# A change to a kernel

A Trainium2 kernel in raw Bass. Each change is traced through the code before it is run; then its result is given, and at the end why.

## The inputs

From the reference program:

~~~python
kernel_name = 'mk_adj_preln_d1_adj_512_c38185'
_drawn_inputs = setup_inputs
def setup_inputs(seed: int = 0):
    np.random.seed(seed)
    _w = jnp.asarray
    def _rec_inputs():
        import jax
        import jax.numpy as jnp
        _gk = jax.random.key(seed)
        x = -0.0005963 + 1.001 * jax.random.normal(jax.random.fold_in(_gk, 1), (6144, 512), jnp.float32)
        _w = (1.0 + jnp.arange(6144, dtype=jnp.float32)) ** -0.5
        _w = _w / _w.mean()
        _pij = jnp.clip(0.000651042 * _w[:, None] * _w[None, :], 0.0, 1.0)
        _a = jax.random.uniform(jax.random.fold_in(_gk, 2), (6144, 6144)) < _pij
        adj = _a.astype(jnp.int32)
        return x, adj
    x, adj = _rec_inputs()
    def _L0_gnn_setup():
        import jax, jax.numpy as jnp
        import numpy as np
        N = 6144
        IN_FEATS = 512
        OUT_FEATS = 64
        NHEADS = 8
        ALPHA = 0.2
        NEG_BIG = -9000000000000000.0
        key = jax.random.key(seed)
        k_x, k_adj, k_w, k_a1, k_a2 = jax.random.split(key, 5)
        x = jax.random.normal(k_x, (N, IN_FEATS), dtype=jnp.float32)
        adj = jax.random.randint(k_adj, (N, N), 0, 2, dtype=jnp.int32)
        gain = 1.414
        bw = gain * np.sqrt(6.0 / (IN_FEATS + OUT_FEATS))
        W = jax.random.uniform(k_w, (NHEADS, IN_FEATS, OUT_FEATS), jnp.float32, -bw, bw)
        ba = gain * np.sqrt(6.0 / (OUT_FEATS + 1))
        a1 = jax.random.uniform(k_a1, (NHEADS, OUT_FEATS), jnp.float32, -ba, ba)
        a2 = jax.random.uniform(k_a2, (NHEADS, OUT_FEATS), jnp.float32, -ba, ba)
        return {'x': x, 'adj': adj, 'W': W, 'a1': a1, 'a2': a2}
    _L0_gnn_all = _L0_gnn_setup()
    _L0_gnn_in = {k: v for k, v in _L0_gnn_all.items() if k in ('W', 'a1', 'a2', )}
    del _L0_gnn_all
    return {
        "x": x,
        "adj": adj,
        "L0_gnn_W": _L0_gnn_in["W"],
        "L0_gnn_a1": _L0_gnn_in["a1"],
        "L0_gnn_a2": _L0_gnn_in["a2"],
    }
def setup_inputs(seed=0):
    import zlib
    import numpy as np
    out = dict(_drawn_inputs(seed))
    spreads = {}
    factors = {}
    for name, (base, spread) in spreads.items():
        noise = np.random.default_rng([zlib.crc32(name.encode()), seed]).standard_normal(out[name].shape)
        drawn = base * np.exp(spread * noise) if base else spread * noise
        out[name] = jnp.asarray(drawn.astype(out[name].dtype))
    for name, factor in factors.items():
        out[name] = (out[name] * factor).astype(out[name].dtype)
    return out
~~~

## The kernel

This version passes the check below. Parts that the changes do not touch are left out, as marked.

~~~python
import concourse.bass as bass
from concourse import mybir
from contextlib import ExitStack
F32 = mybir.dt.float32
BF16 = mybir.dt.bfloat16
I32 = mybir.dt.int32
ALU = mybir.AluOpType
ACT = mybir.ActivationFunctionType
AX = mybir.AxisListType
P = 128
N = 6144
D = 512
H = 8
F = 64
HF = H * F
TILES = N // P
# ... lines 17 to 23 left out
INFO = 2 + 2 * H
GROUP = 1024
GROUPS = N // GROUP
XB = 6
EARLY = 30
HALF = N // 2
# ... lines 30 to 35 stand in the diff
    marks = sorted(marks)
    kept = [0]
    for m in marks[1:]:
        if m - kept[-1] >= narrowest:
            kept.append(m)
    return list(zip(kept[:-1], kept[1:]))
def even_shares(shares):
    marks = [max(8 * PACK * (k > 0), N * k * k // (shares * shares)) for k in range(shares + 1)]
# ... lines 44 to 46 left out
        self.tile, self.lo, self.hi, self.slots = tile, lo, hi, slots
        self.direct, self.rest = blocks
        self.segments = [s for s in segments if lo <= s[0] < hi]
        self.kind, self.place, self.first, self.last = kind, place, first, last
# ... lines 51 to 55 left out
def make_visits():
# ... lines 57 to 61 left out
    half = even_shares(16)
# ... lines 63 to 71 left out
VISITS = make_visits()
V = len(VISITS)
SLOTS = {"A": 40, "B": 24, "C": 16}
# ... lines 75 to 77 left out
LAYOUTS = {1: even_shares(16), 2: even_shares(8), 12: even_shares(4)}
# ... lines 79 to 85 left out
        self.parts, self.group, self.tile, self.kind, self.slots = parts, group, v.tile, v.kind, v.slots
        self.direct, self.rest, self.first, self.last = v.direct, v.rest, v.first, v.last
# ... lines 88 to 90 left out
        self.directs, self.rests = self.n * v.direct, self.n * v.rest
# ... lines 92 to 104 left out
UNITS = make_units()
U = len(UNITS)
GROUPED = [u for u in UNITS if u.last]
BLOCKS = max(u.blocks for u in UNITS)
# ... lines 109 to 124 left out
def segments_of(t):
    return [(lo // PACK, hi // PACK) for lo, hi in LAYOUTS[layout_of(t)]]
def buffer_of(i):
    return i % 6 if i < 2 * EARLY else (i - 2 * EARLY) % 3
def occupant(i):
    return max((k for k in range(i) if buffer_of(k) == buffer_of(i)), default=None)
def adj_landed(i):
    return 16 * sum(buffer_of(k) == buffer_of(i) for k in range(i + 1))
def steps_of(t):
    return sum(2 * (v.slots // 8) - 1 for v in VISITS if v.tile == t)
def cut_count(t):
    return sum(steps_of(s) for s in range(1, t))
# ... lines 137 to 142 left out
def load_adj(sp, sb, adj, i):
    u, t = buffer_of(i), i // 2
    if occupant(i) is not None:
        sp.wait_ge(sb["checked"], occupant(i) + 1)
        if occupant(i) < 2:
            sp.wait_ge(sb["keyed"], 1)
    sp.dma_start(sb["adj_rows"][u][:], adj[t * P:(t + 1) * P, i % 2 * HALF:(i % 2 + 1) * HALF]).then_inc(sb["adj_loaded"][u], 16)
def pack(nc, act, sb, t, half):
    i = 2 * t + half
    act.wait_ge(sb["adj_loaded"][buffer_of(i)], adj_landed(i))
    if t >= 3:
        act.wait_ge(sb["searched"], t - 2)
    if i:
        act.wait_ge(sb["checked"], i)
# ... lines 157 to 162 stand in the diff
    if n == 0 and t >= 3:
        dve.wait_ge(sb["cands_ready"], t - 2)
    ins = nc.vector.max(sb["best"][:, t % 2, 8 * n:8 * n + 8], sb["packed"][:, t % 2, lo:hi])
    if n == len(segments_of(t)) - 1:
        ins.then_inc(sb["best_found"], 1)
def search(nc, dve, sb, t, n):
    lo, hi = segments_of(t)[n]
# ... lines 170 to 172 left out
    ins = nc.vector.max_index(sb["places"][:, t % 2, 8 * n:8 * n + 8], sb["best"][:, t % 2, 8 * n:8 * n + 8], sb["packed"][:, t % 2, lo:hi])
    if n == len(segments_of(t)) - 1:
        ins.then_inc(sb["searched"], 1)
def rank(nc, dve, sb, t, n):
    cut = cut_count(t)
    for v in (v for v in VISITS if v.tile == t):
# ... lines 179 to 182 left out
        first = 8 * PACK * next(s for s, seg in enumerate(LAYOUTS[layout_of(t)]) if seg[0] == v.lo)
        part = sb["cands"][:, t % 2, first:first + 8 * PACK * len(v.segments)]
        best = sb["info" + v.kind][:, v.place, 8 * (n // 2):8 * (n // 2) + 8]
        if n:
            dve.wait_ge(sb["cut_step"], cut + n)
# ... lines 188 to 199 left out
def rise(nc, dve, sb, t):
# ... lines 201 to 203 left out
    for v, first, segments in shares_of(t):
        places = sb["places"][:, t % 2, 8 * first:8 * (first + segments)].unsqueeze(1).to_broadcast([P, PACK, 8 * segments])
        ins = nc.vector.scalar_tensor_tensor(by_byte(sb["risen"], first, segments), places, float(PACK),
                                             by_byte(sb["bases"][layout_of(t)], first, segments), ALU.mult, ALU.add)
    ins.then_inc(sb["rose"], 1)
def candidates(nc, dve, sb, t):
# ... lines 210 to 212 left out
    for v, first, segments in shares_of(t):
        found = sb["best"][:, t % 2, 8 * first:8 * (first + segments)].bitcast(mybir.dt.uint8).rearrange("p (w b) -> p b w", b=PACK)
        ins = nc.vector.scalar_tensor_tensor(by_byte(sb["cands"][:, t % 2], first, segments), found, 81.0,
                                             by_byte(sb["risen"], first, segments), ALU.is_equal, ALU.mult)
    ins.then_inc(sb["cands_ready"], 1)
def scan_step(nc, dve, sb, t, n, first):
    segments = len(segments_of(t))
    if n < segments:
        greatest(nc, dve, sb, t, n)
        if t > first and n == 0:
            rise(nc, dve, sb, t - 1)
        if t > first and n == 1:
            candidates(nc, dve, sb, t - 1)
        return
    search(nc, dve, sb, t, n - segments)
    if t > first:
        steps, n = steps_of(t - 1), n - segments
        for m in range(steps * n // segments, steps * (n + 1) // segments):
            rank(nc, dve, sb, t - 1, m)
def rank_last(nc, dve, sb, t):
    rise(nc, dve, sb, t)
    candidates(nc, dve, sb, t)
    for n in range(steps_of(t)):
        rank(nc, dve, sb, t, n)
def spread_over(costs, rounds):
    whole, done, rounds_of = sum(costs), 0.0, []
    for c in costs:
        rounds_of.append(min(rounds - 1, int((done + c / 2) / whole * rounds)))
        done += c
    return rounds_of
def scan_cost(t, n):
    segments = segments_of(t)
    lo, hi = segments[n % len(segments)]
    return 0.3 + 0.00107 * (hi - lo)
def setup(nc, sb, x, adj, W, a1, a2):
    with ExitStack() as ctx:
# ... lines 249 to 251 left out
        product_done, folded = (ctx.enter_context(nc.semaphore(n)) for n in ("product_done", "folded"))
        block = ctx.enter_context(nc.Block())
        @block.sync
        def _(sp):
            sp.dma_start(sb["x_rows"][:, 0], x[0:P]).then_inc(sb["x_loaded"][0], 16)
            sp.dma_start(a_rows[:, 0], broadcast_rows(a1)).then_inc(a_loaded, 16)
            sp.dma_start(a_rows[:, 1], broadcast_rows(a2)).then_inc(a_loaded, 16)
            for kc in range(KC):
                sp.dma_start(sb["W"][:, kc, :].rearrange("p (h f) -> p h f", h=H),
                             W[:, kc * P:(kc + 1) * P, :].rearrange("h p f -> p h f")).then_inc(w_loaded, 16)
            for u in range(1, 3):
                sp.dma_start(sb["x_rows"][:, u], x[u * P:(u + 1) * P]).then_inc(sb["x_loaded"][u], 16)
            load_adj(sp, sb, adj, 0)
            load_adj(sp, sb, adj, 1)
            for u in range(3, XB):
                sp.dma_start(sb["x_rows"][:, u], x[u * P:(u + 1) * P]).then_inc(sb["x_loaded"][u], 16)
            for i in range(2, 6):
                load_adj(sp, sb, adj, i)
        @block.gpsimd
        def _(pool):
            nc.gpsimd.memset(sb["ones"][:], 1.0).then_inc(ones_set, 1)
            pool.wait_ge(ones_set, 1)
            nc.gpsimd.affine_select(out=sb["ident"][:], in_=sb["ones"][:], compare_op=ALU.is_equal, fill=0.0,
                                    base=0, pattern=[[-1, P]], channel_multiplier=1)
            nc.gpsimd.iota(sb["digits"][:], [[1, N]], base=1, channel_multiplier=0, allow_small_or_imprecise_dtypes=True)
            for t, segments in LAYOUTS.items():
                for _, first, count in shares_of(t):
                    for b in range(PACK):
# ... lines 280 to 285 stand in the diff
                dve.wait_ge(product_done, kc + 1)
                nc.vector.tensor_reduce(sb["Wa"][:, kc, :], product[:, kc % 2].rearrange("p a h f -> p (a h) f"),
                                        AX.X, ALU.add).then_inc(folded, 1)
            dve.wait_ge(a_loaded, 32)
            for kc in range(KC):
                dve.wait_ge(w_loaded, 16 * KC)
                if kc >= 2:
                    dve.wait_ge(folded, kc - 1)
                nc.vector.tensor_tensor(product[:, kc % 2], sb["W"][:, kc, :].rearrange("p (h f) -> p h f", h=H)
                                        .unsqueeze(1).to_broadcast([P, 2, H, F]), a_rows[:], ALU.mult).then_inc(product_done, 1)
                if kc >= 1:
                    fold(kc - 1)
            fold(KC - 1)
def count_early(nc, dve, sb, crowd_done, shares, filled, counted):
    E, n = EARLY_VISITS, [0]
    used = {kind: sb["used" + kind] for kind, _, _ in EARLY_KINDS}
    degree, listed, empty, rising, in_slots, in_rows = (sb[name] for name in ("degree", "listed", "empty", "rising_col", "in_slots", "in_rows"))
    def did(ins):
        n[0] += 1
        ins.then_inc(counted, 1)
# ... lines 306 to 308 left out
    dve.wait_ge(sb["cut_step"], cut_count(EARLY))
    dve.wait_ge(sb["checked"], 2 * EARLY)
    for kind, v0, v1 in EARLY_KINDS:
        did(nc.vector.tensor_scalar(used[kind][:], sb["info" + kind][:, 0:v1 - v0, 0:SLOTS[kind]], 0.0, None, ALU.is_gt))
    did(nc.vector.tensor_reduce(in_rows[:], sb["sums"][:, 0:EARLY], AX.X, ALU.add))
# ... lines 314 to 334 left out
def project_and_scan(nc, sb, x, adj, table, out):
# ... lines 336 to 338 left out
    dve_items = [("key", g, 1.15) for g in range(GROUPS)]
# ... lines 340 to 343 left out
    dve_round = spread_over([c for _, _, c in dve_items], TILES)
    rounds_of = {t: [r for (kind, what, _), r in zip(dve_items, dve_round) if kind == "scan" and what[0] == t] for t in range(1, EARLY)}
    rounds_of[0] = [r for (kind, _, _), r in zip(dve_items, dve_round) if kind == "key"]
    scanned_in = {t: r[-1] for t, r in rounds_of.items()}
    act_items = [(t, half) for t in range(EARLY) for half in range(2)]
    act_round = [max(0, rounds_of[t][0] - 1) for t, half in act_items]
    assert all(act_round[2 * t] >= scanned_in[t - 2] for t in range(2, EARLY))
    with ExitStack() as ctx:
        def buf(name, shape, dtype=F32):
            return ctx.enter_context(nc.sbuf_tensor(name, shape, dtype))
        def psum(name, shape):
            return ctx.enter_context(nc.psum_tensor(name, shape, F32))
        def sem(name):
            return ctx.enter_context(nc.semaphore(name))
        stats = buf("stats", [P, TILES, 6])
        both, gap = buf("both", [P, TILES, 3]), buf("gap", [P, TILES, 3])
# ... lines 360 to 362 left out
        keys = buf("keys", [P, N])
        crowd = buf("crowd", [P, 2, SEGMENTS * 8])
        found = buf("found", [P, 2, SLOTS["A"]])
# ... lines 366 to 373 left out
        block = ctx.enter_context(nc.Block())
        @block.sync
        def _(sp):
            for t in range(TILES):
                if t >= 1:
                    sp.wait_ge(h_copied, t)
                    sp.dma_start(table[(t - 1) * P + 1:t * P + 1], h_rows[:, (t - 1) % HB]).then_inc(stored[(t - 1) % HB], 16)
                if t + XB < TILES:
                    sp.wait_ge(norm_done, t + 1)
                    sp.dma_start(x_rows[:, t % XB], x[(t + XB) * P:(t + XB + 1) * P]).then_inc(x_loaded[t % XB], 16)
                for i in range(6, 2 * EARLY + 3):
                    if act_round[occupant(i)] == t:
                        load_adj(sp, sb, adj, i)
                if t % 2 == 0 and 1 <= t // 2 <= len(COPIED):
                    copy_nodes(sp, sb, x, out, COPIED[t // 2 - 1])
            sp.wait_ge(h_copied, TILES)
            sp.dma_start(table[(TILES - 1) * P + 1:N + 1], h_rows[:, (TILES - 1) % HB]).then_inc(stored[(TILES - 1) % HB], 16)
            for u in range(HB):
                sp.wait_ge(stored[u], 16 * (TILES // HB))
# ... lines 393 to 406 left out
                ins = nc.vector.scalar_tensor_tensor(keys[:, cols], sb["adj_rows"][half][:, g * GROUP - half * HALF:(g + 1) * GROUP - half * HALF],
                                                     float(STEP), sb["digits"][:, cols], ALU.mult, ALU.add)
# ... lines 409 to 509 left out
                        mm = nc.tensor.transpose(psT[:, t % 2, kc], normed[:, t % 2, kc * P:(kc + 1) * P], sb["ident"][:])
# ... lines 511 to 570 left out
def plan(nc, sb, table):
    E, kinds = EARLY_VISITS, EARLY_KINDS
    with ExitStack() as ctx:
        def buf(name, shape, dtype=F32):
            return ctx.enter_context(nc.sbuf_tensor(name, shape, dtype))
        def sem(name):
            return ctx.enter_context(nc.semaphore(name))
        half, listed, in_slots, in_rows = buf("half", [P, E]), sb["listed"], sb["in_slots"], sb["in_rows"]
        most, hi_lo, ext = buf("most", [P, 2 * H]), buf("hi_lo", [H, 2]), buf("ext", [H, 2 * H])
        bound8, spread = buf("bound8", [P, 2 * H]), buf("spread", [P, H])
        raw, bound, flags = buf("raw", [P, TILES, H]), sb["bound"], sb["flags"]
# ... lines 582 to 584 left out
        psC = ctx.enter_context(nc.psum_tensor("psC2", [P, 512], F32))
        psD = ctx.enter_context(nc.psum_tensor("psD2", [P, 512], F32))
        made, step, summed, stored = sem("made"), sem("step"), sem("summed"), sem("mean_stored")
        most_ready, extremes_ready = sem("most_ready"), sem("extremes_ready")
        mean_ready = sem("mean_ready")
        block = ctx.enter_context(nc.Block())
        @block.gpsimd
        def _(pool):
            nc.gpsimd.memset(mean_row[:, 1], 0.0)
# ... lines 594 to 599 stand in the diff
            def did(ins):
                n[0] += 1
                ins.then_inc(step, 1)
            def settle():
                dve.wait_ge(step, n[0])
            did(nc.vector.tensor_reduce(most[:, 0:H], S2(sb).rearrange("p t h -> p h t"), AX.X, ALU.max))
# ... lines 606 to 612 left out
            did(nc.vector.tensor_scalar(ext[:, 0:H], sb["ident"][0:H, 0:H], hi_lo[:, 0:1], None, ALU.mult))
            did(nc.vector.tensor_scalar(ext[:, H:2 * H], sb["ident"][0:H, 0:H], hi_lo[:, 1:2], None, ALU.mult))
# ... lines 615 to 660 left out
        def _(pe):
            pe.wait_ge(made, 1)
            nc.tensor.matmul(psA[:, 0:E], sb["earlier"][:], listed[:], start=True, stop=True)
            nc.tensor.matmul(psB[:, 0:E], sb["ones"][:], listed[:], start=True, stop=True).then_inc(summed, 1)
            pe.wait_ge(most_ready, 1)
            nc.tensor.transpose(psC[0:H, 0:P], most[:, 0:H], sb["ident"][:])
            nc.tensor.transpose(psC[0:H, P:2 * P], most[:, H:2 * H], sb["ident"][:]).then_inc(summed, 1)
            pe.wait_ge(extremes_ready, 1)
            nc.tensor.matmul(psD[:, 0:2 * H], sb["ones"][0:H, :], ext[:], start=True, stop=True).then_inc(summed, 1)
            nc.tensor.matmul(psC[:, 0:HF], sb["ones"][:], sb["node_sum"][:], start=True, stop=True).then_inc(summed, 1)
        @block.sync
        def _(sp):
            sp.wait_ge(mean_ready, 1)
            sp.dma_start(table[N + 1:N + 2], mean_row[:, 0]).then_inc(stored, 16)
            sp.dma_start(table[0:1], mean_row[:, 1]).then_inc(stored, 16)
            sp.wait_ge(stored, 32)
# ... lines 677 to 689 stand in the diff
        at, places, olds = 0, [], []
        for u, w in enumerate(UNITS):
            at = at if at + w.blocks <= size else 0
            old = [k for k in range(u) if places[k] < at + w.blocks and at < places[k] + UNITS[k].blocks]
            places.append(at)
            olds.append(max(old, default=-1))
            at += w.blocks
        return places, olds
    node_at, node_old = ring(RING)
    with ExitStack() as ctx:
        def buf(name, shape, dtype=F32):
            return ctx.enter_context(nc.sbuf_tensor(name, shape, dtype))
        def psum(name, shape):
            return ctx.enter_context(nc.psum_tensor(name, shape, F32))
        def sem(name):
            return ctx.enter_context(nc.semaphore(name))
# ... lines 706 to 710 left out
        slot = buf("slot", [P, RESTS])
        chosen = buf("chosen", [P, RESTS * 40])
        column = buf("list_column", [P, AHEAD, RESTS], mybir.dt.uint32)
        nodes = buf("nodes", [P, RING, TABLE])
        to_row = buf("to_row", [P, TURNS, RESTS, P])
        score = buf("score", [P, 3, BLOCKS, H])
        recip, agg = buf("recip", [P, 2, H]), buf("agg", [P, 2, 2, HF])
        result = buf("result", [P, 4, 2, HF])
        used, degree, half, listed, empty = (buf(n, [P, LV] + more) for n, more in (
            ("late_used", [SLOTS["C"]]), ("late_degree", []), ("late_half", []), ("late_listed", []), ("late_empty", [])))
# ... lines 721 to 726 stand in the diff
        squared, owners, looked_up, facts_done = sem("squared"), sem("owners"), sem("looked_up"), sem("facts_done")
        sides_done = sem("sides_done")
        front_step, columns, added_s, leaky, shifted = sem("front_step"), sem("columns"), sem("added_s"), sem("leaky"), sem("shifted")
        turned, weights, weighted, summed = sem("turned"), sem("weights"), sem("weighted"), sem("rows_summed")
        weights_kept = sem("weights_kept")
        below_done, agg_done, grown_done = sem("below_done"), sem("agg_done"), sem("grown_done")
# ... lines 733 to 738 stand in the diff
        def out_written(g):
            return 16 * sum(lies_in_output(v) == lies_in_output(GROUPED[g]) for v in GROUPED[g % 4:g + 1:4])
        owned = [sum(w.n for w in UNITS[:u]) for u in range(U + 1)]
        def landed(u):
            return 16 * sum(w.blocks for w in UNITS[u % AHEAD:u + 1:AHEAD])
        def looked(array, w, more=INFO):
            width = w.slots + more
            return array[:, 0:w.rests * width].rearrange("p (q c) -> p q c", c=width)
# ... lines 747 to 756 left out
        def _(pool):
            nc.gpsimd.iota(edge_no[:], [[1, longest * P]], base=0, channel_multiplier=0, allow_small_or_imprecise_dtypes=True).then_inc(made, 1)
            nc.gpsimd.iota(list_no[:], [[P, longest]], base=0, channel_multiplier=1, allow_small_or_imprecise_dtypes=True).then_inc(made, 1)
# ... lines 760 to 792 left out
        def _(sp):
            for u in range(U):
                for i in range(2 * EARLY + 3, 2 * TILES):
                    if max(0, act_round[i - 3 - 2 * EARLY]) == u:
                        load_adj(sp, sb, adj, i)
            for k in range(4):
                sp.wait_ge(stored[k], 16 * sum(not lies_in_output(w) for w in GROUPED[k::4]))
                sp.wait_ge(laid[k], 16 * sum(lies_in_output(w) for w in GROUPED[k::4]))
        @block.scalar
        def _(act):
            def square(u):
# ... lines 804 to 810 left out
                for i, v in enumerate(w.parts):
                    nc.scalar.activation(owner[:, u % 2, i * w.rest * P:(i + 1) * w.rest * P], edge_no[:, 0:w.rest * P], ACT.Square,
                                         bias=sb["neg_centre"][:, v:v + 1]).then_inc(squared, 1)
            def facts_out(u):
# ... lines 815 to 823 left out
                nc.scalar.activation(looked(facts[:, u % AHEAD], w, 2), looked(psC, w)[:, :, 0:s + 2], ACT.Copy).then_inc(facts_done, 1)
                nc.scalar.activation(sides[:, u % AHEAD, w.directs:w.blocks], looked(psC, w)[:, :, s + 2:s + INFO], ACT.Copy).then_inc(sides_done, 1)
            def grow(g):
# ... lines 827 to 830 left out
                nc.scalar.activation(result[:, o, 0:w.tiles], agg[:, g % 2, 0:w.tiles], ACT.Relu, scale=-1.0).then_inc(below_done, 1)
                act.wait_ge(below_done, g + 1)
                nc.scalar.activation(result[:, o, 0:w.tiles], result[:, o, 0:w.tiles], ACT.Exp, scale=-1.0).then_inc(grown_done, 1)
# ... lines 834 to 838 left out
                act.dma_start(ot[:, w.tile:w.tile + w.tiles], result[:, g % 4, 0:w.tiles]).then_inc(stored[g % 4], 16)
            act.wait_ge(made, 1)
            square(0)
            square(1)
            facts_out(0)
            square(2)
# ... lines 845 to 866 stand in the diff
                store(u)
        @block.vector
        def _(dve):
            dve.wait_ge(made, 2)
            def own(u):
                if u >= U:
# ... lines 873 to 879 left out
            def front(u):
# ... lines 881 to 885 left out
                pick = chosen[:, 0:q * s].rearrange("p (q s) -> p q s", s=s)
# ... lines 887 to 924 left out
            def weigh(u):
# ... lines 926 to 928 left out
                for lo, hi in ((0, w.directs), (w.directs, w.blocks)):
                    rows = by_head(nodes[:, n0 + lo:n0 + hi, 0:HF])
                    nc.vector.tensor_tensor(rows, rows, psW[:, lo:hi].unsqueeze(3).to_broadcast([P, hi - lo, H, F]),
                                            ALU.mult).then_inc(weighted, 1)
            def normalise(g):
# ... lines 934 to 936 left out
                nc.vector.reciprocal(recip[:, 0:w.tiles], psP[:, o, 1:1 + w.tiles, LOW:TABLE - LOW]).then_inc(recips, 1)
# ... lines 938 to 940 left out
                for k, sums in enumerate((psP[:, o, 0, 0:w.tiles * LOW].rearrange("p (a d) -> p a d", a=w.tiles), psP[:, o, 1:1 + w.tiles, 0:LOW])):
                    ins = nc.vector.tensor_tensor(by_half(agg[:, o, 0:w.tiles, k * LOW:(k + 1) * LOW]), by_half(sums),
                                                  recip[:, 0:w.tiles, k * H // 2:(k + 1) * H // 2].unsqueeze(3)
                                                  .to_broadcast([P, w.tiles, H // 2, F]), ALU.mult)
                ins.then_inc(agg_done, 1)
            def finish(g):
                w, o = GROUPED[g], g % 4
# ... lines 948 to 953 stand in the diff
                ins.then_inc(late_step, 1)
            def settle():
# ... lines 956 to 962 stand in the diff
                for v0, v1 in runs(E, V, lambda v: v.direct):
                    d = VISITS[v0].direct
                    did(nc.vector.tensor_copy(rising[:, v0 - E:v1 - E, 0:d], info[:, v0 - FIRST["C"]:v1 - FIRST["C"], 0:d]))
                settle()
# ... lines 967 to 980 stand in the diff
                settle()
                did(nc.vector.tensor_copy(sb["column"][:, E:V], rising[:]))
                did(nc.vector.tensor_tensor(sb["half_sq"][:, E:V], half[:], half[:], ALU.mult))
            def place_late():
                info, s, flags = sb["infoC"], SLOTS["C"], sb["flags"]
                settle()
# ... lines 987 to 994 left out
                nc.vector.tensor_scalar(sb["neg_centre"][:, E:V], sb["neg_centre"][:, E:V], -1.0, 0.5,
                                        ALU.mult, ALU.add).then_inc(late_planned, 1)
                nc.vector.tensor_reduce(worst[:], flags[:], AX.X, ALU.max).then_inc(worst_ready, 1)
            own(0)
            own(1)
            front(0)
            turn(0)
            own(2)
            front(1)
            turn(1)
# ... lines 1005 to 1022 stand in the diff
            finish(UNITS[U - 2].group)
            normalise(UNITS[U - 1].group)
            finish(UNITS[U - 1].group)
            dve.wait_ge(worst_summed, 1)
            nc.vector.tensor_scalar(flag_f[:], psC[0:1, 0:1], 0.0, None, ALU.is_gt).then_inc(late_step, 1)
            dve.wait_ge(late_step, steps[0] + 1)
            nc.vector.tensor_copy(sb["flag"][:], flag_f[:]).then_inc(late_step, 1)
        @block.tensor
        def _(pe):
            def look_up(u):
                if u >= U:
                    return
                w = UNITS[u]
# ... lines 1036 to 1041 stand in the diff
                for i, v in enumerate(w.parts):
                    for q in range(i * w.rest, (i + 1) * w.rest):
                        mm = nc.tensor.matmul(rows[:, q], owner[:, u % 2, q * P:(q + 1) * P], sb["info" + w.kind][:, VISITS[v].place],
                                              start=True, stop=True)
                mm.then_inc(looked_up, 1)
            def sum_rows(u):
                w, o, n0 = UNITS[u], UNITS[u].group % 2, node_at[u]
                if w.first and w.group >= 2:
                    pe.wait_ge(agg_done, w.group - 1)
                for i in range(w.n):
# ... lines 1052 to 1055 left out
                    for j in range(w.direct):
                        n, a = n0 + i * w.direct + j, opens and j == 0
                        nc.tensor.matmul(low, sb["ident"][:], nodes[:, n, 0:LOW], start=a, stop=False)
                        nc.tensor.matmul(high, sb["ident"][:], nodes[:, n, LOW:TABLE], start=a, stop=False)
                    pe.wait_ge(weighted, 2 * u + 2)
                    pe.wait_ge(turned, u + 1)
                    for j in range(w.rest):
                        r, z = i * w.rest + j, ends and j == w.rest - 1
                        n = n0 + w.directs + r
# ... lines 1065 to 1076 stand in the diff
                    nc.tensor.matmul(psC[:, 0:LV], sb["earlier"][:], listed[:], start=True, stop=True)
                    nc.tensor.matmul(psC[:, LV:2 * LV], sb["ones"][:], listed[:], start=True, stop=True).then_inc(late_placed, 1)
            pe.wait_ge(worst_ready, 1)
            pe.wait_ge(sides_done, U)
            nc.tensor.matmul(psC[0:1, 0:1], worst[:], sb["ones"][:, 0:1], start=True, stop=True).then_inc(worst_summed, 1)
def lay_out_s2(nc, sb, s2_rows):
    BATCH = 4
    with ExitStack() as ctx:
        s2T = ctx.enter_context(nc.sbuf_tensor([H, N], F32))
        ps = ctx.enter_context(nc.psum_tensor([P, 2, 512], F32))
# ... lines 1087 to 1089 left out
        stored = ctx.enter_context(nc.semaphore())
        stored_too = ctx.enter_context(nc.semaphore("stored_too"))
        block = ctx.enter_context(nc.Block())
        @block.tensor
        def _(pe):
            for b in range(TILES // BATCH):
                if b >= 2:
                    pe.wait_ge(copied_odd if b % 2 else copied, b // 2)
                for j in range(BATCH):
                    mm = nc.tensor.transpose(ps[0:H, b % 2, j * P:(j + 1) * P], S2(sb)[:, b * BATCH + j], sb["ident"][:])
                mm.then_inc(transposed, 1)
        @block.vector
        def _(dve):
            for b in range(0, TILES // BATCH, 2):
                dve.wait_ge(transposed, b + 1)
                nc.vector.tensor_copy(s2T[:, b * 512:(b + 1) * 512], ps[0:H, 0]).then_inc(copied, 1)
        @block.scalar
        def _(act):
            for b in range(1, TILES // BATCH, 2):
                act.wait_ge(transposed, b + 1)
                nc.scalar.activation(s2T[:, b * 512:(b + 1) * 512], ps[0:H, 1], ACT.Copy).then_inc(copied_odd, 1)
        @block.sync
        def _(sp):
            sp.wait_ge(copied, TILES // BATCH // 2)
            sp.wait_ge(copied_odd, TILES // BATCH // 2)
            sp.dma_start(s2_rows[0:H // 2], s2T[0:H // 2]).then_inc(stored, 16)
            sp.wait_ge(stored, 16)
        @block.gpsimd
        def _(pool):
            pool.wait_ge(copied, TILES // BATCH // 2)
            pool.wait_ge(copied_odd, TILES // BATCH // 2)
            pool.dma_start(s2_rows[H // 2:H], s2T[H // 2:H]).then_inc(stored_too, 16)
            pool.wait_ge(stored_too, 16)
def dense_attention(nc, sb, x, adj, table, s2_rows, out):
    PAIR = 2
    PAIRS = H // PAIR
    BANKS = N // 512
    with ExitStack() as ctx:
        s2b = ctx.enter_context(nc.sbuf_tensor([P, PAIR, N], F32))
        h_pair = ctx.enter_context(nc.sbuf_tensor([P, TILES, PAIR * F], F32))
        adj_rows = ctx.enter_context(nc.sbuf_tensor([P, N], I32))
# ... lines 1131 to 1134 left out
        rowsum = ctx.enter_context(nc.sbuf_tensor([P, PAIR], F32))
        recip = ctx.enter_context(nc.sbuf_tensor([P, PAIR], F32))
        probsT = ctx.enter_context(nc.sbuf_tensor([P, 2, 512], F32))
        x_part = ctx.enter_context(nc.sbuf_tensor([P, PAIR * F], F32))
        fin = ctx.enter_context(nc.sbuf_tensor([P, 4, PAIR * F], F32))
        psT = ctx.enter_context(nc.psum_tensor([P, 2, 512], F32))
        psO = ctx.enter_context(nc.psum_tensor([P, 2, 512], F32))
        sem = lambda name: ctx.enter_context(nc.semaphore(name))
        pair_loaded, adj_loaded, x_loaded = sem("pair_loaded"), sem("adj_loaded"), sem("x_loaded")
# ... lines 1144 to 1149 left out
        block = ctx.enter_context(nc.Block())
# ... lines 1151 to 1217 left out
        def _(act):
            with act.Fori(0, PAIRS) as g:
                with act.Fori(0, TILES) as t:
                    step = g * TILES + t
                    for u in range(PAIR):
                        act.wait_ge(max_done, 2 * step + u + 1)
                        nc.scalar.activation(probs[:, u], probs[:, u], ACT.Exp, bias=rowmax[:, u:u + 1],
                                             accum_out=rowsum[:, u:u + 1]).then_inc(probs_done, 1)
                    act.wait_ge(fin_neg, 2 * step + 2)
                    nc.scalar.activation(fin[:, 2], fin[:, 1], ACT.Exp).then_inc(fin_exp, 1)
        @block.tensor
        def _(pe):
            pe.sem_inc(summed_bank, 1)
            with pe.Fori(0, PAIRS) as g:
                with pe.Fori(0, TILES) as t:
                    step = g * TILES + t
                    pe.wait_ge(pair_loaded, 48 * g + 48)
                    pe.wait_ge(fin_neg, 2 * step + 1)
                    for u in range(PAIR):
                        pe.wait_ge(probs_done, 2 * step + u + 1)
                        def turn_bank(b):
# ... lines 1239 to 1241 left out
                            for j in range(4):
                                mm = nc.tensor.transpose(psT[:, b % 2, j * P:(j + 1) * P],
                                                         probs[:, u, (4 * b + j) * P:(4 * b + j + 1) * P], sb["ident"][:])
                            mm.then_inc(transposed, 1)
                        def sum_bank(b):
                            k = 2 * BANKS * step + u * BANKS + b
                            pe.wait_ge(probsT_done, k + 1)
                            for j in range(4):
                                mm = nc.tensor.matmul(psO[:, u, 0:F], probsT[:, b % 2, j * P:(j + 1) * P],
# ... lines 1251 to 1255 left out
                        for b in range(BANKS):
                            if b + 1 < BANKS:
                                turn_bank(b + 1)
                            mm = sum_bank(b)
def build(nc, x, adj, W, a1, a2, out):
    table = nc.dram_tensor("table", (N + 2, TABLE), F32).ap()
    s2_rows = nc.dram_tensor("s2_rows", (H, N), F32).ap()
    with ExitStack() as ctx:
        def buf(name, shape, dtype=F32):
            return ctx.enter_context(nc.sbuf_tensor(name, shape, dtype))
        sb = {name: buf(name, shape) for name, shape in (("ident", [P, P]), ("ones", [P, P]),
                                                         ("s12", [P, 2, TILES, H]))}
        sb["flag"] = buf("flag", [1, 1], I32)
        with ExitStack() as edges:
            def tmp(name, shape, dtype=F32):
                sb[name] = edges.enter_context(nc.sbuf_tensor(name, shape, dtype))
# ... lines 1272 to 1278 left out
            tmp("row_no", [P, 1])
            tmp("flags", [P, TILES + V + H])
            tmp("bound", [P, TILES, H])
            tmp("column", [P, V, DIRECT], mybir.dt.uint32)
            widest = 8 * max(len(s) for s in LAYOUTS.values())
            tmp("best", [P, 2, widest])
            tmp("places", [P, 2, widest], mybir.dt.uint32)
# ... lines 1286 to 1295 stand in the diff
                sb[name] = edges.enter_context(nc.semaphore(name))
            sb["copied"] = edges.enter_context(nc.semaphore("nodes_copied"))
            sb["adj_loaded"] = [edges.enter_context(nc.semaphore(f"adj_loaded{u}")) for u in range(6)]
            with ExitStack() as scan:
                for name, shape, dtype in (("W", [P, KC, HF], F32), ("Wa", [P, KC, 2 * H], F32), ("x_rows", [P, XB, D], F32),
                                           ("digits", [P, N], F32), ("node_sum", [P, HF], F32), ("adj_rows3", [P, HALF], I32),
                                           ("adj_rows4", [P, HALF], I32), ("adj_rows5", [P, HALF], I32)):
                    sb[name] = scan.enter_context(nc.sbuf_tensor("sb_" + name, shape, dtype))
                sb["adj_rows"] = [sb[f"adj_rows{k}"] for k in range(6)]
                sb["x_loaded"] = [scan.enter_context(nc.semaphore(f"x_loaded{u}")) for u in range(XB)]
                for kind, v0, v1 in EARLY_KINDS:
                    sb["used" + kind] = scan.enter_context(nc.sbuf_tensor("used" + kind, [P, v1 - v0, SLOTS[kind]], F32))
# ... lines 1308 to 1338 left out
~~~

## The check

Each version is built for the chip and then run in the instruction-level simulator with its race detector on. The run must end, and the outputs must be finite and agree with the reference within bounds. A version can fail by a data race, a semaphore race, a deadlock, NaN or inf, wrong values, a read of memory that it has not written, or a refusal by the build. The simulator fills memory that was never written with NaN and refuses most reads of bytes that still belong to an earlier tile. The race detector takes semaphore waits and drains, with what follows from them, as order. Queue order serves between TensorE's matmuls and transposes, except in the row-tile case below; on another engine it does not order a compute instruction's write after an earlier compute instruction's read, whatever the distance. It also counts as data races, when nothing orders them, two engines on one PSUM bank and 32-partition quadrant, reads included; two matmuls from different row tiles of one tiling mode into one bank and quadrant; and two Pool instructions in which different Q7 cores both read or both write the same 16 partitions, the cores being counted from each operand's start partition. A wait on an engine's compute instruction covers its earlier compute instructions. Most reads of SBUF or PSUM bytes last written under another tensor's name are refused, padding included.

## Change 1, to the kernel above

~~~diff
--- before.py
+++ after.py
@@ -30,6 +30,15 @@
 COPY_TILES, COPY_ROWS = 2, 8
 COPIED = tuple(range(0, 22, COPY_TILES)) + (46,)
 PACK = 4
+FP8 = mybir.dt.float8e4
+PAIRS = 4
+WORDS = HALF // (2 * PAIRS)
+UNIT = 1472
+LIFT = UNIT * 2 * sum(8 ** k for k in range(PAIRS))
+KEYS = 24
+CHOICES = KEYS * 2 * PAIRS
+LATE = TILES - EARLY
+PICK_STEPS = 8
 def cuts(shares, inside=(), narrowest=8):
     marks = {0, N} | set(range(0, N, 512)) | set(inside)
     marks |= {narrowest * round(N * (k / shares) ** 2 / narrowest) for k in range(1, shares)}
@@ -157,6 +166,15 @@
     words = sb["packed"][:, t % 2, half * HALF // PACK:(half + 1) * HALF // PACK]
     nc.scalar.activation(words.bitcast(mybir.dt.uint8), sb["adj_rows"][buffer_of(i)][:], ACT.Square, bias=sb["eight"][:], scale=-17.0,
                          accum_out=sb["sums"][:, t, half:half + 1]).then_inc(sb["checked"], 1)
+def sign(nc, act, sb, i, folded):
+    t, half, late = i // 2, i % 2, i - 2 * EARLY
+    act.wait_ge(sb["adj_loaded"][buffer_of(i)], adj_landed(i))
+    act.wait_ge(sb["checked"], i)
+    if late >= 4:
+        act.wait_ge(folded, late - 3)
+    signs = sb["packed"][:, t % 2, half * HALF // PACK:(half + 1) * HALF // PACK].bitcast(FP8)
+    nc.scalar.activation(signs, sb["adj_rows"][buffer_of(i)][:], ACT.Sign, bias=sb["below_one"][:],
+                         accum_out=sb["sums"][:, t, half:half + 1], saturate=False).then_inc(sb["checked"], 1)
 def greatest(nc, dve, sb, t, n):
     lo, hi = segments_of(t)[n]
     dve.wait_ge(sb["checked"], 2 * t + 1 if hi <= HALF // PACK else 2 * t + 2)
@@ -280,6 +298,7 @@
                         for s in range(count):
                             nc.gpsimd.memset(by_byte(sb["bases"][t], first, count)[:, b, 8 * s:8 * s + 8], float(1 + b + segments[first + s][0]))
             nc.gpsimd.memset(sb["eight"][:], 8.0)
+            nc.gpsimd.memset(sb["below_one"][:], -0.5)
         @block.vector
         def _(dve):
             def fold(kc):
@@ -594,6 +613,21 @@
             nc.gpsimd.affine_select(out=sb["earlier"][:], in_=sb["ones"][:], compare_op=ALU.is_gt, fill=0.0,
                                     base=0, pattern=[[1, P]], channel_multiplier=-1).then_inc(made, 1)
             nc.gpsimd.iota(sb["row_no"][:], [[0, 1]], base=1, channel_multiplier=1, allow_small_or_imprecise_dtypes=True).then_inc(made, 1)
+            nc.gpsimd.memset(sb["two_ones"], 1.0)
+            nc.gpsimd.iota(sb["word_no"], [[WORDS // 2, 2], [0, WORDS // 2]], base=0, channel_multiplier=0,
+                           allow_small_or_imprecise_dtypes=True).then_inc(made, 1)
+            pool.wait_ge(made, 3)
+            nc.gpsimd.iota(sb["word_no"][0:1], [[0, 2], [1, WORDS // 2]], base=0, channel_multiplier=0, allow_small_or_imprecise_dtypes=True)
+            for half, first, count in ((0, 0, KEYS * 2 // 3), (1, KEYS * 2 // 3, KEYS // 3)):
+                nc.gpsimd.iota(sb["origin"][:, first:first + count], [[0, count], [2 * WORDS, PAIRS], [1, 2]],
+                               base=HALF * half + 1 + 2 * LIFT, channel_multiplier=0, allow_small_or_imprecise_dtypes=True)
+            for k in range(PAIRS):
+                nc.gpsimd.memset(sb["masks"][:, k, 0:1], 1 << 3 * k)
+                nc.gpsimd.memset(sb["masks"][:, k, 1:2], 6 << 3 * k)
+        @block.scalar
+        def _(act):
+            for k in range(PAIRS):
+                nc.scalar.activation(sb["digit"][:, k], sb["ident"][:], ACT.Copy, scale=float(2 ** (25 + 3 * k)))
         @block.vector
         def _(dve):
             n = [0]
@@ -677,13 +711,9 @@
 def attend_edges(nc, sb, x, adj, table, out):
     AHEAD, TURNS, RING, LOW = 3, 4, 36, HF // 2
     late = next(u for u, w in enumerate(UNITS) if w.tile >= EARLY)
-    COUNTED = late - 6
-    dve_items = [(t, n) for t in range(EARLY, TILES) for n in range(2 * len(segments_of(t)))]
-    dve_round = spread_over([scan_cost(*item) for item in dve_items], COUNTED)
-    rounds_of = {t: [r for (s, _), r in zip(dve_items, dve_round) if s == t] for t in range(EARLY, TILES)}
-    scanned_in = {t: r[-1] for t, r in rounds_of.items()}
-    act_items = [(t, half) for t in range(EARLY, TILES) for half in range(2)]
-    act_round = [rounds_of[t][0] - 1 for t, half in act_items]
+    COUNTED = LATE
+    assert COUNTED <= late - 6
+    act_round = [(i - 1) // 2 for i in range(2 * LATE)]
     E = next(k for k, v in enumerate(VISITS) if v.tile >= EARLY)
     LV, E0 = V - E, E - FIRST["C"]
     def ring(size):
@@ -721,6 +751,8 @@
         rising, late_sums, worst, flag_f = buf("late_rising", [P, LV, DIRECT]), buf("late_sums", [P, LV]), buf("worst", [P, 1]), buf("flag_f", [1, 1])
         psC, psP = psum("psC", [P, 512]), psum("psP", [P, 2, 3, 512])
         psW = psum("psW", [P, 64, H])
+        keys, code, word = buf("word_keys", [P, KEYS]), buf("code", [P, KEYS], I32), buf("word", [P, KEYS])
+        places, hits = buf("word_columns", [P, KEYS, 2 * PAIRS]), buf("hits", [P, KEYS, 2 * PAIRS], I32)
         gathered = [sem(f"gathered{u}") for u in range(AHEAD)]
         x_added, stored, laid = ([sem(f"{n}{u}") for u in range(4)] for n in ("x_added", "out_stored", "out_added"))
         made = sem("counted")
@@ -733,6 +765,7 @@
         recips, bent = sem("recips"), sem("bent")
         late_step, late_counted, late_placed, late_planned = sem("late_step"), sem("late_counted"), sem("late_placed"), sem("late_planned")
         worst_ready, worst_summed, late_cleared = sem("worst_ready"), sem("worst_summed"), sem("late_cleared")
+        folded, topped, picked = sem("folded"), sem("topped"), sem("picked")
         block = ctx.enter_context(nc.Block())
         xt = x.rearrange("(t p) d -> p t d", p=P)
         ot = out.rearrange("(t p) d -> p t d", p=P)
@@ -845,22 +878,20 @@
             facts_out(1)
             square(3)
             facts_out(2)
-            for item, r in zip(act_items, act_round):
-                if r < 0:
-                    pack(nc, act, sb, *item)
+            sign(nc, act, sb, 2 * EARLY, folded)
             for u, w in enumerate(UNITS):
-                due = [item for item, r in zip(act_items, act_round) if r == u]
+                due = [2 * EARLY + n for n, r in enumerate(act_round) if n and r == u]
                 act.wait_ge(shifted, u + 1)
                 nc.scalar.activation(psW[:, 0:w.blocks], score[:, 2, 0:w.blocks], ACT.Exp).then_inc(weights, 1)
                 nc.scalar.activation(nodes[:, node_at[u]:node_at[u] + w.blocks, HF:TABLE], score[:, 2, 0:w.blocks], ACT.Exp).then_inc(weights_kept, 1)
                 facts_out(u + 3)
                 square(u + 4)
-                for item in due[:1]:
-                    pack(nc, act, sb, *item)
+                for i in due[:1]:
+                    sign(nc, act, sb, i, folded)
                 if u >= 1 and UNITS[u - 1].last:
                     grow(UNITS[u - 1].group)
-                for item in due[1:]:
-                    pack(nc, act, sb, *item)
+                for i in due[1:]:
+                    sign(nc, act, sb, i, folded)
                 store(u - 4)
             grow(UNITS[U - 1].group)
             for u in range(U - 4, U):
@@ -948,6 +979,38 @@
                 dve.wait_ge(grown_done, g + 1)
                 nc.vector.scalar_tensor_tensor(result[:, o, 0:w.tiles], result[:, o, 0:w.tiles], -1.0, agg[:, g % 2, 0:w.tiles],
                                                ALU.add, ALU.max).then_inc(bent, 1)
+            def top(n, half):
+                dve.wait_ge(folded, 2 * n + half + 1)
+                if half:
+                    ins = nc.vector.max(keys[:, 16:24], psC[:, 0:WORDS])
+                else:
+                    nc.vector.max(keys[:, 0:8], psC[:, 0:WORDS // 2])
+                    ins = nc.vector.max(keys[:, 8:16], psC[:, WORDS // 2:WORDS])
+                ins.then_inc(topped, 1)
+            def pick(n):
+                step = PICK_STEPS * n
+                found = sb["cands"][:, 0, 0:CHOICES]
+                best = sb["infoC"][:, E0 + n, 0:SLOTS["C"]]
+                by_word = [P, KEYS, 2 * PAIRS]
+                dve.wait_ge(topped, 2 * n + 2)
+                nc.vector.tensor_scalar(code[:], keys[:], float(LIFT + 100), 1.0 / UNIT, ALU.add, ALU.mult).then_inc(picked, 1)
+                dve.wait_ge(picked, step + 1)
+                nc.vector.scalar_tensor_tensor(word[:], code[:], -float(UNIT), keys[:], ALU.mult, ALU.add).then_inc(picked, 1)
+                nc.vector.tensor_tensor(hits[:], code[:].unsqueeze(2).to_broadcast(by_word),
+                                        sb["masks"][:].rearrange("p k b -> p (k b)").unsqueeze(1).to_broadcast(by_word),
+                                        ALU.bitwise_and).then_inc(picked, 1)
+                dve.wait_ge(picked, step + 2)
+                nc.vector.scalar_tensor_tensor(places[:], word[:].unsqueeze(2).to_broadcast(by_word), 2.0, sb["origin"],
+                                               ALU.mult, ALU.add).then_inc(picked, 1)
+                dve.wait_ge(picked, step + 4)
+                nc.vector.scalar_tensor_tensor(found, hits[:].rearrange("p w c -> p (w c)"), 0.0, places[:].rearrange("p w c -> p (w c)"),
+                                               ALU.is_gt, ALU.mult).then_inc(picked, 1)
+                dve.wait_ge(picked, step + 5)
+                nc.vector.max(best[:, 0:8], found).then_inc(picked, 1)
+                dve.wait_ge(picked, step + 6)
+                nc.vector.match_replace(found, best[:, 0:8], found, 0.0).then_inc(picked, 1)
+                dve.wait_ge(picked, step + 7)
+                nc.vector.max(best[:, 8:16], found).then_inc(picked, 1)
             steps = [0]
             def did(ins):
                 steps[0] += 1
@@ -956,7 +1019,7 @@
                 dve.wait_ge(late_step, steps[0])
             def count_late():
                 info, s, flags = sb["infoC"], SLOTS["C"], sb["flags"]
-                dve.wait_ge(sb["cut_step"], cut_count(TILES))
+                dve.wait_ge(picked, PICK_STEPS * LATE)
                 dve.wait_ge(sb["checked"], 2 * TILES)
                 dve.wait_ge(late_cleared, 1)
                 did(nc.vector.tensor_scalar(used[:], info[:, E0:E0 + LV, 0:s], 0.0, None, ALU.is_gt))
@@ -967,14 +1030,14 @@
                 did(nc.vector.tensor_reduce(degree[:], used[:], AX.X, ALU.add))
                 did(nc.vector.tensor_reduce(late_sums[:], sb["sums"][:, EARLY:TILES], AX.X, ALU.add))
                 settle()
-                did(nc.vector.tensor_scalar(late_sums[:], late_sums[:], -64.0 * N, None, ALU.add))
+                did(nc.vector.tensor_scalar(late_sums[:], late_sums[:], float(N), None, ALU.add))
                 did(nc.vector.tensor_tensor(listed[:], degree[:], sb["taken"][:, E:V], ALU.subtract))
                 did(nc.vector.tensor_scalar(empty[:], degree[:], 0.0, None, ALU.is_equal))
                 settle()
                 nc.vector.tensor_scalar(listed[:], listed[:], 0.0, None, ALU.max).then_inc(late_counted, 1)
                 did(nc.vector.scalar_tensor_tensor(rising[:, :, 0:1], empty[:].unsqueeze(2), float(N + 1), rising[:, :, 0:1],
                                                    ALU.mult, ALU.add))
-                did(nc.vector.scalar_tensor_tensor(flags[:, EARLY:TILES], degree[:], 17.0, late_sums[:],
+                did(nc.vector.scalar_tensor_tensor(flags[:, EARLY:TILES], degree[:], 2.0, late_sums[:],
                                                    ALU.mult, ALU.not_equal))
                 dve.wait_ge(late_counted, 1)
                 did(nc.vector.tensor_scalar(half[:], listed[:], 0.5, None, ALU.mult))
@@ -1005,18 +1068,20 @@
             for u in range(U):
                 front(u + 2)
                 score_edges(u)
+                if 1 <= u <= LATE:
+                    top(u - 1, 1)
                 own(u + 3)
                 if u >= 2 and UNITS[u - 2].last:
                     finish(UNITS[u - 2].group)
                 weigh(u)
                 turn(u + 2)
+                if 1 <= u <= LATE:
+                    pick(u - 1)
+                if u < LATE:
+                    top(u, 0)
                 if u >= 1 and UNITS[u - 1].last:
                     normalise(UNITS[u - 1].group)
-                for (t, n), r in zip(dve_items, dve_round):
-                    if r == u:
-                        scan_step(nc, dve, sb, t, n, EARLY)
                 if u == COUNTED:
-                    rank_last(nc, dve, sb, TILES - 1)
                     count_late()
                 if u == COUNTED + 1:
                     place_late()
@@ -1036,6 +1101,8 @@
                 pe.wait_ge(owners, owned[u + 1])
                 if u >= 1:
                     pe.wait_ge(sides_done, u)
+                if 4 <= u < 4 + LATE:
+                    pe.wait_ge(topped, 2 * (u - 4) + 2)
                 if u > COUNTED + 3:
                     pe.wait_ge(late_planned, 1)
                 rows = looked(psC, w)
@@ -1065,12 +1132,29 @@
                         nc.tensor.matmul(low, to_row[:, u % TURNS, r], nodes[:, n, 0:LOW], start=False, stop=z)
                         mm = nc.tensor.matmul(high, to_row[:, u % TURNS, r], nodes[:, n, LOW:TABLE], start=False, stop=z)
                 mm.then_inc(summed, 1)
+            def fold(n, half):
+                i = 2 * n + half
+                pe.wait_ge(sb["checked"], 2 * EARLY + i + 1)
+                if half:
+                    pe.wait_ge(topped, i)
+                else:
+                    pe.wait_ge(sides_done, n + 4)
+                pairs = sb["packed"][:, n % 2, half * HALF // PACK:(half + 1) * HALF // PACK].bitcast(BF16)
+                nc.tensor.matmul(psC[:, 0:WORDS], sb["two_ones"], sb["word_no"], start=True, stop=False)
+                for k in range(PAIRS):
+                    mm = nc.tensor.matmul(psC[:, 0:WORDS], sb["digit"][:, k], pairs[:, k * WORDS:(k + 1) * WORDS],
+                                          start=False, stop=(k == PAIRS - 1))
+                mm.then_inc(folded, 1)
             look_up(0)
             look_up(1)
             look_up(2)
             for u in range(U):
                 look_up(u + 3)
+                if u < LATE:
+                    fold(u, 0)
                 sum_rows(u)
+                if u < LATE:
+                    fold(u, 1)
                 if u == COUNTED:
                     pe.wait_ge(late_counted, 1)
                     pe.wait_ge(sides_done, u + 4)
@@ -1286,10 +1370,16 @@
             tmp("risen", [P, PACK * widest])
             tmp("cands", [P, 2, PACK * widest])
             tmp("eight", [P, 1])
+            tmp("below_one", [P, 1])
+            tmp("masks", [P, PAIRS, 2], I32)
             tmp("packed", [P, 2, N // PACK])
             for t, segments in LAYOUTS.items():
                 tmp(f"bases{t}", [P, 8 * PACK * len(segments)])
             sb["bases"] = {t: sb[f"bases{t}"] for t in LAYOUTS}
+            sb["digit"] = sb["bases1"][:, 0:PAIRS * P // 2].bitcast(BF16).rearrange("p (k c) -> p k c", k=PAIRS)
+            sb["word_no"] = sb["bases2"][0:2, 0:WORDS // 2].bitcast(BF16)
+            sb["two_ones"] = sb["bases12"][0:2, 0:P // 2].bitcast(BF16)
+            sb["origin"] = sb["risen"][:, 0:CHOICES].rearrange("p (w c) -> p w c", w=KEYS)
             for k in range(3):
                 tmp(f"adj_rows{k}", [P, HALF], I32)
             for name in ("keyed", "best_found", "searched", "checked", "cands_ready", "cut_step", "rose"):
~~~

### Trace

1. The hunks in order.
- Constants: `WORDS` = 3072/8 = 384, `UNIT` = 1472, `LIFT` = 1472·2·585 = 1722240, `KEYS` = 24, `CHOICES` = 192, `LATE` = 18.
- `sign`: ScalarE writes `packed` as FP8, accumulates into `sums`, increments `checked`, waits on `folded`.
- `setup`: memset of `below_one`.
- `plan`: GpSimd fills `two_ones`, `word_no`, `origin`, `masks`, with one more `made`; ScalarE fills `digit`.
- `attend_edges` head: `COUNTED` = 18, new `act_round`.
- Buffers `keys`, `code`, `word`, `places`, `hits`; semaphores `folded`, `topped`, `picked`.
- ScalarE loop: `pack` becomes `sign`.
- VectorE: `top` reads `psC`; `pick` writes `cands` and `infoC`.
- `count_late`: waits on `picked`; constants N and 2.0.
- VectorE loop: scan removed, `top` and `pick` placed.
- `look_up`: waits on `topped`.
- `fold`: five matmuls into `psC[:, 0:WORDS]`.
- `build`: `below_one`, `masks`; views onto `bases1`, `bases2`, `bases12`, `risen`.

2. The views. `LAYOUTS[1]` has 16 shares, so `bases1` is up to 512 wide and 256 are needed. `bases2` is up to 256 wide and 192 are needed. `bases12` is up to 128 wide and 64 are needed. `risen` is 4·128 wide against 192. All are slices of the named tensors, so the bytes keep their names. `plan` is its own block; the lines that order the blocks in `build` are left out.

3. GpSimd in `plan`. The first iota writes `word_no` on partitions 0 and 1: 0 for 192 columns, then 192. `pool.wait_ge(made, 3)` counts affine_select, the `row_no` iota and this iota, so 3 is reached only by that last one. The overwrite of partition 0 with 0..191 twice is therefore ordered. TensorE's `pe.wait_ge(made, 1)` is still met by affine_select first. The column sum over two partitions gives 0..383, and each part is exact in bf16. The `origin` halves and the `masks` columns are disjoint. All these operands start at partition 0, so each 16-partition group is written by the same core each time.

4. The arithmetic. `Sign` of adj − 0.5 gives ±1, in e4m3 0x38 or 0xB8. A bf16 word holds low byte a and high byte b. For b = 0x38 the exponent is 112; a = 0x38 gives 2^-15·(1+56/128) = 184·2^-22. For a = 0xB8 the top bit enters the exponent: 113, twice that. Times 2^25 the unit is 184·8 = 1472 = `UNIT`. The digits are: neither edge −2, a only −1, b only +2, both +1. Adding 2 gives 0, 1, 4, 3. Mask 1 selects a (1, 3) and mask 6 selects b (4, 3). Radix 8 holds 0..4, so the decode is consistent. Sums stay under 2^24.

5. The `code` conversion. (keys + LIFT + 100)/1472 = code + (w+100)/1472, a fraction from 0.068 to 0.328. Rounding and truncation both give code. Then `word` = w − LIFT, and `places` = 2w − 2·LIFT + origin = 2w + HALF·half + 1 + 768k + b. That is the column plus 1. Origin is about 3.45 million, exact in fp32. `sums` adds to 2·degree − N, so adding N and comparing with 2·degree matches. An overflow of the 8 or 16 slots raises `flags`; the dense path that follows it exists in the code.

6. `packed` slots. `sign` uses t % 2 with t = 30 + n; `fold` uses n % 2, the same slot. `sign` for late = 4 rewrites slot 0 half 0 and waits `folded` ≥ 1, which is `fold(0, 0)`, the reader. `fold` waits `checked` ≥ 60+i+1, the increment of that very `sign`. `act_round` is −1, 0, 0, 1, 1, …, 17; item 0 is issued before the loop and `if n` skips it. `load_adj` for i = 63 waits `checked` ≥ 61 through `occupant` = 60. These close.

7. The bank `psC`, writer by writer. `fold(n, 0)` waits `sides_done` ≥ n+4, the copy of `facts_out(n+3)`, the last ScalarE reader of `look_up(n+3)`. `top(n, 0)` waits `folded` ≥ 2n+1. `fold(n, 1)` waits `topped` ≥ 2n+1, carried by the second max, which covers the first. `look_up(n+4)` waits `topped` ≥ 2n+2 for u = 4..21, so n = 0..17. The next `fold(n+1, 0)` follows `look_up(n+4)` in the TensorE queue and waits `sides_done` ≥ n+5. At u = 18 the `late_placed` matmuls wait `late_counted`, after `picked` ≥ 144, and `sides_done` ≥ 22. The change keeps the relative offsets `COUNTED + 3`. No collision is found.

8. A cycle? In round u TensorE runs `look_up(u+3)`, needing `top(u-1, 1)`, which VectorE issues in round u after `score_edges(u)`. `top(u-1, 1)` needs `fold(u-1, 1)`, which needs `top(u-1, 0)` from round u−1 and `sum_rows(u-1)`, which needs `weigh(u-1)`, earlier. `own(u+2)` came in round u−1. `facts_out(u+3)` sits in ScalarE round u after `shifted` ≥ u+1. `fold(u, 0)` needs late item 2u, issued in ScalarE round u−1; `fold(u, 1)` needs 2u+1, in round u after `facts_out(u+3)`. That `sign` waits `folded` ≥ 2u−2, long past. Item 2u+2 waits `folded` ≥ 2u−1. The waits inside `front`, `turn`, `grow` and `store` are left out. The printed waits form no cycle.

9. Same-engine write after read on `keys`. `pick(n)` reads `keys` in steps 1 and 2; `top(n+1, 0)` then writes `keys[:, 0:16]`. The wait `picked` ≥ step+2 covers both reads. `top(n+1, 1)` comes later still. Reading in `pick` follows `topped` ≥ 2n+2, covering all three max writes.

10. Across picks. `code` is read by steps 2 and 3, covered by step+4. `word` is read by step 4 (step+4). `hits` and `places` are read by step 5 (step+5). `found` is read last by step 8, `nc.vector.max(best[:, 8:16], found)`, which brings `picked` to 8n+8. Does the next write of `found` wait for it? In `pick(n+1)`, the first wait on `picked` is ≥ 8(n+1)+1, met by the increment of that pick's own first instruction. A wait on an engine's compute instruction covers its earlier compute instructions, so step 8 is covered. Moreover `topped` ≥ 2n+4 covers it too. Inside a pick, `match_replace` waits step+6 for the max that read `found`. Increments come from one FIFO engine; the Trainium skill, "PSUM — Partial Sum Buffer", states that the VectorE queue is strict FIFO.

11. Operand legality. `bitwise_and` has int32 on both inputs and the output. The matmuls are bf16 by bf16 into 384 fp32 columns, within one bank; `start=True` on the first only. The first matmul has K = 2 rows, M = 128; the next four have K = 128, into the same bank. Are these different row tiles of one tiling mode? The K = 2 operand starts at partition 0, a small row tile at row 0; the others use the whole array, a different mode, and no second row tile exists. `scalar_tensor_tensor` for `places` has two 3-D operands, one broadcast, both at partition 0. Iota writes 192 and 0..191 in bf16 with the imprecise flag set. Whether the builder accepts `saturate=False` with `accum_out` onto FP8, or mixed int32 and fp32 inputs, the Trainium skill does not say. SBUF growth is 3·96 + 2·768 + 36 bytes; the total cannot be formed.

12. Removed scan. The waits on `searched`, `best_found`, `cands_ready` and `cut_step` for late tiles go; their late readers go with them. `late_cleared` orders a clearing whose lines are left out; if it touches `infoC` slots written by `pick`, `pick` has no wait on it, and the printed lines do not decide this.

13. Weighing. No printed line shows a fault. The riskiest new access is VectorE reading `psC` between TensorE and ScalarE uses, closed by `pe.wait_ge(topped, 2 * (u - 4) + 2)` and `pe.wait_ge(sides_done, n + 4)`. The remaining doubts are builder acceptance and `late_cleared`. The forecast is a pass.

Verdict before the run: it passes the check (chance of passing: 57 in 100).

### Result

The version passed the check.

## Why change 1 passed

A near version failed with a data race:

~~~text
PsumBankConflict: PSUM bank conflict (core 0): PE WRITE(psC) and the earlier Activation WRITE(psC) both use PSUM bank 0, partitions 0-31, and nothing orders them: the earlier instruction is Activation instruction #371 and engine PE is only synchronized with Activation instructions through #369.
Prior Instruction I-5871 : ACT Activation wait:S[shifted]>=1 out=[dt.float32@psC_set+432:[[512, 128], [1, 64]]] in=[dt.float32@score_set+160:[[240, 128], [1, 64]], 0, 1, 0] func=ActivationFunctionType.Exp  update:S[weights]++1
[cut]
~~~

From that version to this one:

~~~diff
--- before.py
+++ after.py
@@ -750,7 +750,6 @@
             ("late_used", [SLOTS["C"]]), ("late_degree", []), ("late_half", []), ("late_listed", []), ("late_empty", [])))
         rising, late_sums, worst, flag_f = buf("late_rising", [P, LV, DIRECT]), buf("late_sums", [P, LV]), buf("worst", [P, 1]), buf("flag_f", [1, 1])
-        psC, psP, psK = psum("psC", [P, 512]), psum("psP", [P, 2, 3, 512]), psum("psK", [P, 512])
-        psW = psC[:, 512 - BLOCKS * H:].rearrange("p (b h) -> p b h", h=H)
-        assert max(w.rests * (w.slots + INFO) for w in UNITS) <= 512 - BLOCKS * H
+        psC, psP = psum("psC", [P, 512]), psum("psP", [P, 2, 3, 512])
+        psW = psum("psW", [P, 64, H])
         keys, code, word = buf("word_keys", [P, KEYS]), buf("code", [P, KEYS], I32), buf("word", [P, KEYS])
         places, hits = buf("word_columns", [P, KEYS, 2 * PAIRS]), buf("hits", [P, KEYS, 2 * PAIRS], I32)
@@ -984,8 +983,8 @@
                 dve.wait_ge(folded, 2 * n + half + 1)
                 if half:
-                    ins = nc.vector.max(keys[:, 16:24], psK[:, 0:WORDS])
+                    ins = nc.vector.max(keys[:, 16:24], psC[:, 0:WORDS])
                 else:
-                    nc.vector.max(keys[:, 0:8], psK[:, 0:WORDS // 2])
-                    ins = nc.vector.max(keys[:, 8:16], psK[:, WORDS // 2:WORDS])
+                    nc.vector.max(keys[:, 0:8], psC[:, 0:WORDS // 2])
+                    ins = nc.vector.max(keys[:, 8:16], psC[:, WORDS // 2:WORDS])
                 ins.then_inc(topped, 1)
             def pick(n):
@@ -1070,17 +1069,17 @@
                 front(u + 2)
                 score_edges(u)
-                own(u + 3)
                 if 1 <= u <= LATE:
                     top(u - 1, 1)
+                own(u + 3)
                 if u >= 2 and UNITS[u - 2].last:
                     finish(UNITS[u - 2].group)
                 weigh(u)
                 turn(u + 2)
-                if u >= 1 and UNITS[u - 1].last:
-                    normalise(UNITS[u - 1].group)
                 if 1 <= u <= LATE:
                     pick(u - 1)
                 if u < LATE:
                     top(u, 0)
+                if u >= 1 and UNITS[u - 1].last:
+                    normalise(UNITS[u - 1].group)
                 if u == COUNTED:
                     count_late()
@@ -1103,4 +1102,6 @@
                 if u >= 1:
                     pe.wait_ge(sides_done, u)
+                if 4 <= u < 4 + LATE:
+                    pe.wait_ge(topped, 2 * (u - 4) + 2)
                 if u > COUNTED + 3:
                     pe.wait_ge(late_planned, 1)
@@ -1135,10 +1136,12 @@
                 i = 2 * n + half
                 pe.wait_ge(sb["checked"], 2 * EARLY + i + 1)
-                if i:
+                if half:
                     pe.wait_ge(topped, i)
+                else:
+                    pe.wait_ge(sides_done, n + 4)
                 pairs = sb["packed"][:, n % 2, half * HALF // PACK:(half + 1) * HALF // PACK].bitcast(BF16)
-                nc.tensor.matmul(psK[:, 0:WORDS], sb["two_ones"], sb["word_no"], start=True, stop=False)
+                nc.tensor.matmul(psC[:, 0:WORDS], sb["two_ones"], sb["word_no"], start=True, stop=False)
                 for k in range(PAIRS):
-                    mm = nc.tensor.matmul(psK[:, 0:WORDS], sb["digit"][:, k], pairs[:, k * WORDS:(k + 1) * WORDS],
+                    mm = nc.tensor.matmul(psC[:, 0:WORDS], sb["digit"][:, k], pairs[:, k * WORDS:(k + 1) * WORDS],
                                           start=False, stop=(k == PAIRS - 1))
                 mm.then_inc(folded, 1)
~~~

The tightest place is PSUM. `psC` takes one bank, `psP` 2·3 = 6 and `psW` (64·8 = 512 fp32) one, so all 8 banks are used and `fold` must share one.

The near version gave `fold` its own `psK` and moved `psW` into the tail of `psC`. The message names ScalarE's `Exp` (I-5871, `wait:S[shifted]>=1`, 64 columns at +432) and a later TensorE write to `psC`, which the counts place at `look_up(3)`: TensorE is synchronized through #369, the `Exp` is #371, and one `sign` stands between it and the last copy of `facts_out(2)`. That call waits `sides_done` ≥ 3, from `facts_out(2)`, which stands before the `Exp` in the ScalarE queue and does not cover it. The rule is in the check and in the Trainium skill, "PSUM — Partial Sum Buffer": two engines on one bank and quadrant collide even on disjoint columns.

This version keeps `psW = psum("psW", [P, 64, H])` and puts `fold` in `psC`, where each turn is handed on. `fold(n, 0)` waits `pe.wait_ge(sides_done, n + 4)`, the last ScalarE copy of `look_up(n+3)`. `top` waits `folded`. `fold(n, 1)` waits `topped` ≥ 2n+1. `look_up(n+4)` waits `pe.wait_ge(topped, 2 * (u - 4) + 2)`. That last wait is met by `top(n, 1)`, which VectorE issues in round n+1, just ahead of the `own(n + 4)` that the same call also waits for. The simulator pass settles nothing about the chip.

The trace in hindsight. Step 7 decided it: it followed `psC` through `fold`, `top` and `look_up` and named the waits that order them. Step 8 cited the wrong call in one place: `look_up(u+3)` waits for `own(u+3)`, issued in round u after `top(u-1, 1)`, not for `own(u+2)`. Step 2 rested on left-out lines for the layout widths and block order, step 8 for the waits in `front`, `turn`, `grow` and `store`, and step 12 for `late_cleared`. The pass settles, for the build and the simulator, that `saturate=False` with `accum_out` onto FP8 and the mixed int32 and fp32 inputs are accepted, that SBUF fits, that no cycle forms, and that `pick` has no race with the clearing behind `late_cleared`.

To carry over. When a change adds a PSUM user with all 8 banks taken, list every engine that touches the bank it will share and find a wait for each hand-over; disjoint columns of one bank and quadrant do not keep engines apart.
